# A change to a kernel

A Trainium2 kernel in raw Bass. Each change is traced through the code before it is run; then its result is given, and at the end why.

## The inputs

From the reference program:

~~~python
kernel_name = 'mk_vit_tower_d1_tok_img768_r4_e944db'
~~~

The reference program's inputs, by name, type and shape:

~~~text
x: float32 [64, 4, 96, 96]
L0_tok_ln1_g: float32 [4096]
L0_tok_ln1_b: float32 [4096]
L0_tok_W_proj: float32 [4096, 192]
L0_tok_b_proj: float32 [192]
L0_tok_ln2_g: float32 [192]
L0_tok_ln2_b: float32 [192]
L0_attn_theta: float32 [96]
L0_attn_W_combine: float32 [192, 96]
L0_ffn_router_w: float32 [8, 192]
L0_ffn_Wg: float32 [8, 768, 192]
L0_ffn_Wu: float32 [8, 768, 192]
L0_ffn_Wd: float32 [8, 192, 768]
~~~

## The kernel

This version passes the check below. Parts that the changes do not touch are left out, as marked.

~~~python
import math
from contextlib import ExitStack
import concourse.bass as bass
from concourse import mybir
def vit_tower(nc, x, ln1_g, ln1_b, w_proj, b_proj, ln2_g, ln2_b, theta, w_comb, router,
              w_exp, out, slot_x, pair_y):
    f32 = mybir.dt.float32
    f16 = mybir.dt.float16
    bf16 = mybir.dt.bfloat16
    i32 = mybir.dt.int32
    u32 = mybir.dt.uint32
    ALU = mybir.AluOpType
    ACT = mybir.ActivationFunctionType
    AX = mybir.AxisListType.X
    TILES, P, KT, TOK = x.shape
    D = w_proj.shape[1]
    D2 = D - P
    KD = KT * P
    SEQ = 9
    IMGS = TOK // SEQ
    NTOK = out.shape[0]
    LAST = NTOK - (TILES - 1) * TOK
    Q = theta.shape[0]
    HEADS = 12
    DK = Q // HEADS
    HB = 4
    HA = HEADS // HB
    DX = DK + 1
    E, _, EW = w_exp.shape
    HID = 768
    W2 = 2 * HID
    BLK = 256
    STEPS = HID // BLK
    HT = BLK // P
    CHUNK = P
    CHUNKS = (2 * NTOK + E * (CHUNK - 1)) // CHUNK
    ROW = D + (P - D2) + 1
    NP = 4
    PW = EW // NP
    STAGES = 3
    GROUPS = [(0, 3), (3, 5)]
    EPS = 1e-5
    BIG = 512.0
    MAGIC = 1.5 * 2.0 ** 23
    TWO_PI_A = 6.28125
    TWO_PI_B = 2 * math.pi - TWO_PI_A
    RSQRT_SEED = float(0x5F3759DF)
    EARLY = 4
    def spread(ap, dim, n):
        shape = list(ap.shape)
        shape[dim] = n
        return ap.broadcast_to(shape)
    ctx = ExitStack()
    with ctx:
        def sb(name, shape, dt=f32):
            return ctx.enter_context(nc.sbuf_tensor(name, shape, dt))
        def sem(name):
            return ctx.enter_context(nc.semaphore(name))
        experts = sb("experts", [P, E * EW])
        flat = experts[:, :]
        hi_w = flat.bitcast(f16)
        lo_w = flat.bitcast(bf16)
        at = EARLY * EW
        gw = flat[:, at:at + KT * (D + 1)].rearrange("p (k d) -> p k d", k=KT)
        at += KT * (D + 1)
        xbuf = flat[:, at:at + 2 * KT * TOK].rearrange("p (b k t) -> p b k t", b=2, k=KT)
        at += 2 * KT * TOK
        GS = 4
        NG = KT // GS
        sq = flat[:, at:at + 2 * GS * TOK].rearrange("p (b k t) -> p b k t", b=2, k=GS)
        at += 2 * GS * TOK
        def carve(size, dt=f32):
            nonlocal at
            at += size
            assert at <= E * EW
            return flat[:, at - size:at].bitcast(dt)
        diff = carve(P, i32)
        part = carve(TOK, i32)
        imgd = carve(TOK, i32).rearrange("p (i r) -> p i r", i=IMGS)
        mask_f = carve(3 * TOK).rearrange("p (a t) -> p a t", a=3)
        csum = carve(2 * D).rearrange("p (a d) -> p a d", a=2)
        ssq = carve(2 * TOK).rearrange("p (a t) -> p a t", a=2)
        blank = carve(ROW - 1)
        spare_pair = carve(CHUNKS, i32)
        theta_b = carve(Q)
        e_iota_i = carve(E, i32)
        c_iota_i = carve(CHUNKS * E, i32).rearrange("p (c e) -> p c e", e=E)
# ... lines 88 to 92 left out
        ones = sb("ones", [P, P])
# ... lines 94 to 96 left out
        before = sb("before", [P, P], bf16)
# ... lines 98 to 106 left out
        bproj_b = sb("bproj_b", [P, D])
# ... lines 108 to 112 left out
        c1 = sb("c1", [P, D])
        c2 = sb("c2", [P, D])
# ... lines 115 to 123 left out
        h1 = sb("h1", [P, TILES, D])
        qx = sb("qx", [P, TILES, HEADS, DX])
        qh = sb("qh", [P, 2, 3, Q], f16)
        QAB = 3 * 2 * HEADS * 4 * DK // 2
        PRB = HB * HA * TOK
        ANG = 3 * 3 * Q
        shared = sb("shared", [P, QAB + PRB + ANG])
        qab = shared[:, 0:QAB].bitcast(f16).rearrange("p (t s h r d) -> p t s h r d", t=3, s=2, h=HEADS, r=4)
        probs = shared[:, QAB:QAB + PRB].rearrange("p (b a t) -> p b a t", b=HB, a=HA)
        ang = shared[:, QAB + PRB:QAB + PRB + ANG].rearrange("p (i t q) -> p i t q", i=3, t=3)
        TP = TOK + 1
        qabT = sb("qabT", [P, 2 * HA, TP], f16)
        rden = sb("rden", [P, 3, HEADS])
# ... lines 137 to 161 left out
        def reuse_shared(words, dt=f32):
            nonlocal at2
            at2 += words
            assert at2 <= QAB + PRB + ANG
            return shared[:, at2 - words:at2].bitcast(dt)
# ... lines 167 to 170 left out
        hid = reuse_shared(2 * BLK).rearrange("p (j n) -> p j n", j=2)
        hh = reuse_shared(BLK, f16).rearrange("p (j h t) -> p j h t", j=2, h=HT)
        hl = reuse_shared(BLK, bf16).rearrange("p (j h t) -> p j h t", j=2, h=HT)
        yc = reuse_shared(2 * D).rearrange("p (j d) -> p j d", j=2)
        got = yy
        BANK = 512
        ps = ctx.enter_context(nc.psum_tensor("ps", [P, 8 * BANK], f32))
        def pcol(b, off, n, rows=P):
            return ps[0:rows, b * BANK + off:b * BANK + off + n]
        ps_qT = pcol(7, 0, BANK).bitcast(f16)
        def emb_at(t):
            return t * 256 if t < GROUPS[0][1] else 2 * BANK + (t - GROUPS[0][1]) * 256
        def ssq_at(t):
            return BANK + 256 + t if t < GROUPS[0][1] else 2 * BANK + 460 + t - GROUPS[0][1]
        w_in = [sem(f"w_in{j}") for j in range(4)]
        x0_in = [sem(f"x0_in{j}") for j in range(4)]
        x_in = [sem("x_in0"), sem("x_in1")]
# ... lines 188 to 197 left out
        csum_ready = sem("csum_ready")
        c_bcast = sem("c_bcast")
        sq_ready = sem("sq_ready")
        sq_used = sem("sq_used")
        ssq_ready = sem("ssq_ready")
        ssq_done = sem("ssq_done")
# ... lines 204 to 236 left out
        act_ready = sem("act_ready")
        hid_ready = sem("hid_ready")
# ... lines 239 to 242 left out
        y_ready = sem("y_ready")
# ... lines 244 to 249 left out
        N_CONSTS = 7 * 16
        KC = KT // 4
        def wait_x(eng, t, j):
            if t == 0:
                eng.wait_ge(x0_in[j], 16)
            else:
                eng.wait_ge(x_in[t % 2], 16 * ((t + 1) // 2))
        block = ctx.enter_context(nc.Block())
        @block.sync
        def _(sp):
            def load_x(t):
                if t >= 2:
                    sp.wait_ge(tok_done, t - 1)
                    sp.wait_ge(sq_ready, NG * (t - 1))
                sp.dma_start(xbuf[:, t % 2], x[t]).then_inc(x_in[t % 2], 16)
            def load_piece(n):
                e, j = divmod(n, NP)
                k = n % STAGES
                if n >= STAGES:
                    sp.wait_ge(split_done, n - STAGES + 1)
                sp.dma_start(stage[:, k, :], w_exp[e, :, j * PW:(j + 1) * PW]).then_inc(stage_in[k], 16)
            sp.dma_start(gcol[:, :], ln1_g).then_inc(gain_in, 16)
            wsrc = w_proj.rearrange("(p k) d -> p k d", p=P)
            for j in range(4):
                ks = slice(j * KC, (j + 1) * KC)
                sp.dma_start(wraw[:, ks, :], wsrc[:, ks, :]).then_inc(w_in[j], 16)
                sp.dma_start(xbuf[:, 0, ks, :], x[0, :, ks, :]).then_inc(x0_in[j], 16)
            sp.dma_start(bcol[:, :], ln1_b).then_inc(bias_in, 16)
            for dst, src in ((theta_b, theta), (ln2g_b, ln2_g), (ln2b_b, ln2_b), (bproj_b, b_proj)):
                sp.dma_start(dst[:, :], spread(src.rearrange("(o n) -> o n", o=1), 0, P)).then_inc(consts_in, 16)
            sp.dma_start(wcomb[:, :], w_comb).then_inc(consts_in, 16)
            sp.dma_start(rt1[:, :], router[0:P, :]).then_inc(consts_in, 16)
            sp.dma_start(rt2[:, :], router[P:D, :]).then_inc(consts_in, 16)
            load_x(1)
            for n in range(0, 3):
                load_piece(n)
            load_x(2)
            for n in range(3, 7):
                load_piece(n)
            load_x(3)
            for n in range(7, 11):
                load_piece(n)
            load_x(4)
            sp.wait_ge(pool_consts, 1)
            slots = slot_x.rearrange("(c p) w -> p c w", p=CHUNK)
            sp.dma_start(slots[:, :, 0:ROW - 1], spread(blank[:, :].rearrange("p (o w) -> p o w", o=1), 1, CHUNKS)).then_inc(blank_out, 16)
            sp.dma_start(slots[:, :, ROW - 1:ROW].bitcast(i32), spare_pair[:, :].rearrange("p (c o) -> p c o", o=1),
                         allow_slow_non_contiguous=True).then_inc(blank_out, 16)
            for n in range(11, NP * E):
                load_piece(n)
            sp.wait_ge(scattered, 16 * 2 * TILES)
            def load_chunk(c, j, reuse):
                if reuse:
                    sp.wait_ge(y_out[j % 2], 8 * (c - j) + (16 * (j // 2) - 16))
                sp.dma_start(xc[:, j, :], slot_x[bass.ts(c, CHUNK), :]).then_inc(xc_in[j], 16)
# ... lines 305 to 322 left out
        def _(pool):
            steps = [0]
            def link(ins):
                steps[0] += 1
                ins.then_inc(pchain, 1)
                pool.wait_ge(pchain, steps[0])
            g = nc.gpsimd
            g.memset(ones[:, :], 1.0)
            g.memset(halfpi[:, :], math.pi / 2)
            g.memset(blank[:, :], 0.0)
            g.memset(ones_b[:, :], 1.0)
            g.memset(qx[:, :, :, :], 1.0)
            for c in range(CHUNKS // 2):
                g.memset(pow8[:, :, c:c + 1], 8.0 ** c)
            link(g.iota(diff[:, :], pattern=[[-1, P]], base=0, channel_multiplier=1))
            for b in range(HB):
                r = slice(32 * b, 32 * b + 32)
                link(g.iota(part[r, :], pattern=[[0, TOK]], base=0, channel_multiplier=1))
                link(g.iota(imgd[r, :, :], pattern=[[1, IMGS], [0, SEQ]], base=0, channel_multiplier=-1))
            g.iota(e_iota_i[:, :], pattern=[[1, E]], base=0, channel_multiplier=0)
            g.iota(c_iota_i[:, :, :], pattern=[[1, CHUNKS], [0, E]], base=0, channel_multiplier=0)
            g.iota(m_iota_i[:, :, :], pattern=[[0, E], [CHUNK, TILES]], base=0, channel_multiplier=0)
            for t in range(TILES):
                for k in range(2):
                    g.iota(xs[:, t, k, ROW - 1:ROW].bitcast(i32), pattern=[[0, 1]], base=k * NTOK + t * TOK, channel_multiplier=1)
            g.iota(validi[:, :], pattern=[[TOK, TILES]], base=0, channel_multiplier=1)
            g.iota(spare_pair[:, :], pattern=[[CHUNK, CHUNKS]], base=2 * NTOK, channel_multiplier=1).then_inc(pool_consts, 1)
            for t in range(TILES):
                if t >= 2:
                    pool.wait_ge(ssq_done, t - 1)
                acc = ssq[:, t % 2, :]
                for j in range(NG):
                    n = NG * t + j
                    pool.wait_ge(sq_ready, n + 1)
                    s = sq[:, n % 2]
                    link(g.tensor_tensor(s[:, 0:2], s[:, 0:2], s[:, 2:4], ALU.add))
                    if j == 0:
                        g.tensor_tensor(acc, s[:, 0], s[:, 1], ALU.add).then_inc(sq_used, 1)
                    else:
                        link(g.tensor_tensor(s[:, 0], s[:, 0], s[:, 1], ALU.add))
                        g.tensor_tensor(acc, acc, s[:, 0], ALU.add).then_inc(sq_used, 1)
                    pool.wait_ge(sq_used, n + 1)
                pool.sem_inc(ssq_ready, 1)
            pool.wait_ge(blank_out, 32)
            pool.wait_ge(xs_ready, 2)
            pool.wait_ge(pos_ready, 1)
            for t in range(TILES):
                rows = TOK if t < TILES - 1 else LAST
                for k in range(2):
                    pool.indirect_dma_start(
                        out=slot_x, out_offset=bass.IndirectOffsetOnAxis(ap=posi[0:rows, k, t:t + 1], axis=0),
                        in_=xs[0:rows, t, k, :], in_offset=None).then_inc(scattered, 16)
            for c in range(CHUNKS):
                pool.wait_ge(y_ready, c + 1)
                pool.indirect_dma_start(
                    out=pair_y, out_offset=bass.IndirectOffsetOnAxis(ap=xc[:, c % 4, ROW - 1:ROW].bitcast(u32), axis=0),
                    in_=yc[:, c % 2, :], in_offset=None).then_inc(y_out[c % 2], 16)
        @block.scalar
        def _(sc):
            a = nc.scalar
            def squares(t):
                for j in range(NG):
                    n = NG * t + j
                    wait_x(sc, t, j * GS // KC)
                    if n >= 2:
                        sc.wait_ge(sq_used, n - 1)
                    a.activation(sq[:, n % 2], xbuf[:, t % 2, j * GS:(j + 1) * GS, :], ACT.Square).then_inc(sq_ready, 1)
            def high_part(n):
                e, j = divmod(n, NP)
                to = 2 * e * EW + j * PW
                if n == NP * 2:
                    sc.wait_ge(csum_ready, 1)
                if n == NP * EARLY:
                    sc.wait_ge(tok_done, TILES)
                    sc.wait_ge(ssq_done, TILES)
                    sc.wait_ge(blank_out, 32)
                sc.wait_ge(stage_in[n % STAGES], 16 * (n // STAGES + 1))
                a.copy(hi_w[:, to:to + PW], stage[:, n % STAGES, :]).then_inc(hi_done, 1)
            def cosine(n, dst, src):
                sc.wait_ge(abs_ready, n + 1)
                a.activation(dst, src, ACT.Sin, bias=halfpi[0:TOK, 0:1], scale=-1.0).then_inc(cos_ready, 1)
            def attend(t):
                sc.wait_ge(qT_done, t + 1)
                a.copy(qabT[:, :, 0:TOK], ps_qT[:, 0:2 * HA * TP].rearrange("p (g t) -> p g t", t=TP)[:, :, 0:TOK]).then_inc(qT_ready, 1)
                sc.wait_ge(scores_done, t + 1)
                if t >= 1:
                    sc.wait_ge(pv_done, t)
                a.activation(probs[0:TOK].rearrange("p b a t -> p b (a t)"),
                             ps[0:TOK, 3 * BANK:7 * BANK].rearrange("p (b n) -> p b n", b=HB)[:, :, 0:HA * TOK],
                             ACT.Exp, scale=DK ** -0.5).then_inc(probs_ready, 1)
            def after(g):
                t0, t1 = GROUPS[g]
                n = t1 - t0
                sc.wait_ge(oT_done, g + 1)
                a.copy(oT[:, 0:n, :], pcol(1, 0, n * TOK, Q).rearrange("p (t c) -> p t c", t=n)).then_inc(oT_ready, 1)
                sc.wait_ge(xn_ready, g + 1)
                sc.wait_ge(xnT_done, g + 1)
                a.copy(xnT[:, 0, 0:n, :], pcol(5, 0, n * TOK).rearrange("p (t c) -> p t c", t=n))
                a.copy(xnT[0:D2, 1, 0:n, :], pcol(6, 0, n * TOK, D2).rearrange("p (t c) -> p t c", t=n)).then_inc(xnT_ready, 1)
# ... lines 422 to 424 left out
                    last = a.copy(xs[0:TOK, t0:t1, k, D:ROW - 1], xs[0:TOK, t0:t1, 0, P:D])
                last.then_inc(xs_ready, 1)
            sc.wait_ge(pool_consts, 1)
            squares(0)
            cosine(0, ctheta[0:TOK, :], ang[0:TOK, 0, 0, :])
            squares(1)
            for n in range(0, 4):
                high_part(n)
            squares(2)
            for n in range(4, 8):
                high_part(n)
            squares(3)
            squares(4)
            cosine(1, ang[0:TOK, 1], ang[0:TOK, 0])
            attend(0)
            for n in range(8, 12):
                high_part(n)
            attend(1)
            attend(2)
# ... lines 444 to 452 left out
            after(1)
            sc.wait_ge(gap_ready, 1)
            a.activation(gexp[:, :], gap[:, :], ACT.Exp).then_inc(gexp_ready, 1)
            for n in range(20, NP * E):
                high_part(n)
            def silu(n, s):
                sc.wait_ge(gu_done, n + 1)
                if not (isinstance(n, int) and n < 2):
                    sc.wait_ge(hid_ready, n - 1)
                a.activation(act[:, s % 2, :], pcol(s % 4, 0, BLK), ACT.Silu).then_inc(act_ready, 1)
            def hidden_high(n, s):
                sc.wait_ge(hidT_done, n + 1)
                a.copy(hh[:, s % 2], pcol(4 + s % 2, 0, BLK).rearrange("p (h t) -> p h t", h=HT)).then_inc(hh_ready, 1)
            def rows_high(c, j):
                sc.wait_ge(xcT_done, c + 1)
                a.copy(x1h[:, j % 2], pcol(7, 0, 2 * CHUNK).rearrange("p (k t) -> p k t", k=2)).then_inc(xh_ready, 1)
            def round4(first, last, c0, n0):
                for s in range(4 * STEPS):
                    j, r = divmod(s, STEPS)
                    silu(n0 + s, s)
                    if not (first and s == 0):
                        hidden_high(n0 + (s - 1), s - 1)
                    if r == 1 and not (last and j == 3):
                        rows_high(c0 + (j + 1), j + 1)
# ... lines 477 to 483 left out
        def _(dve):
            v = nc.vector
            steps = [0]
            def link(ins):
                steps[0] += 1
                ins.then_inc(vchain, 1)
                dve.wait_ge(vchain, steps[0])
            def low_part(n):
                e, j = divmod(n, NP)
                to = 2 * e * EW + j * PW
                dve.wait_ge(hi_done, n + 1)
                v.tensor_tensor(lo_w[:, to + EW:to + EW + PW], stage[:, n % STAGES, :], hi_w[:, to:to + PW], ALU.subtract).then_inc(split_done, 1)
            def rsqrt(var, t0, t1):
                vv, y, w = (rs[0:TOK, i, t0:t1] for i in (1, 0, 2))
                link(v.tensor_scalar(vv, var, 1.0, EPS, ALU.mult, ALU.add))
                link(v.tensor_scalar(rsi[0:TOK, t0:t1], vv.bitcast(i32), -0.5, RSQRT_SEED, ALU.mult, ALU.add))
                at = rsi[0:TOK, t0:t1].bitcast(f32)
                for _ in range(3):
                    link(v.scalar_tensor_tensor(w, at, -0.5, at, ALU.mult, ALU.mult))
                    link(v.tensor_tensor(w, w, vv, ALU.mult))
                    link(v.scalar_tensor_tensor(y, w, 1.5, at, ALU.add, ALU.mult))
                    at = y
            def normalize(dst, src, t0, t1):
                for t in range(t0, t1):
                    last = v.bn_stats(bns[0:TOK, t, :], src(t))
                link(last)
                for t in range(t0, t1):
                    last = v.bn_aggr(mv[0:TOK, t, :], bns[0:TOK, t, :])
                link(last)
                rsqrt(mv[0:TOK, t0:t1, 1], t0, t1)
                for t in range(t0, t1):
                    d = dst(t)
                    last = v.tensor_scalar(d, src(t)[:, 0:d.shape[1]], mv[0:TOK, t, 0:1], rs[0:TOK, 0, t:t + 1], ALU.subtract, ALU.mult)
                return last
            def reduce_angle(src, dst):
                link(v.tensor_scalar(dst(0), src, 1 / (2 * math.pi), MAGIC, ALU.mult, ALU.add))
                v.tensor_scalar(dst(1), dst(0), MAGIC, -TWO_PI_A, ALU.subtract, ALU.mult)
                link(v.tensor_scalar(dst(2), dst(0), MAGIC, -TWO_PI_B, ALU.subtract, ALU.mult))
                link(v.tensor_tensor(dst(0), dst(1), src, ALU.add))
                link(v.tensor_tensor(dst(1), dst(0), dst(2), ALU.add))
                v.scalar_tensor_tensor(dst(0), dst(1), -1.0, dst(1), ALU.mult, ALU.max).then_inc(abs_ready, 1)
            dve.wait_ge(gain_in, 16)
            v.memset(gw[:, :, D:D + 1], 1.0)
# ... lines 527 to 551 left out
            dve.wait_ge(bias_in, 16)
            v.tensor_reduce(csum[:, 0, :], gw[:, :, 0:D].rearrange("p k d -> p d k"), AX, ALU.add)
            link(v.tensor_tensor(wraw, wraw, spread(bcol[:, :].rearrange("p (k o) -> p k o", o=1), 2, D), ALU.mult))
            v.tensor_reduce(csum[:, 1, :], wraw.rearrange("p k d -> p d k"), AX, ALU.add).then_inc(csum_ready, 1)
            for n in range(0, 8):
                low_part(n)
            dve.wait_ge(c_bcast, 1)
            v.tensor_copy(c1[:, :], pcol(7, 0, D))
            link(v.tensor_tensor(c2[:, :], pcol(7, D, D), bproj_b[:, :], ALU.add))
            def front(g):
                t0, t1 = GROUPS[g]
                n = t1 - t0
                dve.wait_ge(tok_done, t1)
                dve.wait_ge(ssq_done, t1)
                nm, msq, var = (small[0:TOK, i, t0:t1] for i in range(3))
                emb = ps[0:TOK, emb_at(t0):emb_at(t0) + n * 256].rearrange("p (t c) -> p t c", c=256)
                link(v.tensor_scalar(nm, emb[:, :, D], -1.0 / KD, None, ALU.mult))
                link(v.tensor_tensor(msq, nm, nm, ALU.mult))
                link(v.scalar_tensor_tensor(var, ps[0:TOK, ssq_at(t0):ssq_at(t0) + n], 1.0 / KD, msq, ALU.mult, ALU.subtract))
                rsqrt(var, t0, t1)
                for t in range(t0, t1):
                    last = v.scalar_tensor_tensor(y0[0:TOK, t, :], c1[0:TOK, :], small[0:TOK, 0, t:t + 1], emb[:, t - t0, 0:D], ALU.mult, ALU.add)
                link(last)
                for t in range(t0, t1):
                    last = v.scalar_tensor_tensor(y1[0:TOK, t, :], y0[0:TOK, t, :], rs[0:TOK, 0, t:t + 1], c2[0:TOK, :], ALU.mult, ALU.add)
                link(last)
                link(normalize(lambda t: y0[0:TOK, t, :], lambda t: y1[0:TOK, t, :], t0, t1))
                row = lambda w: spread(w[0:TOK, :].rearrange("p (o d) -> p o d", o=1), 1, n)
                link(v.tensor_tensor(y1[0:TOK, t0:t1, :], y0[0:TOK, t0:t1, :], row(ln2g_b), ALU.mult))
                link(v.tensor_tensor(h0[0:TOK, t0:t1, :], y1[0:TOK, t0:t1, :], row(ln2b_b), ALU.add))
                link(normalize(lambda t: y0[0:TOK, t, 0:Q], lambda t: h0[0:TOK, t, :], t0, t1))
                reduce_angle(y0[0:TOK, t0:t1, 0:Q], lambda i: ang[0:TOK, i, 0:n, :])
                dve.wait_ge(cos_ready, g + 2)
                qg = qx[0:TOK, t0:t1, :, 0:DK]
                v.tensor_tensor(qg, ang[0:TOK, 1, 0:n, :].rearrange("p t (h d) -> p t h d", d=DK),
                                spread(ctheta[0:TOK, :].rearrange("p (o h d) -> p o h d", o=1, d=DK), 1, n), ALU.mult).then_inc(q_ready, 1)
                dve.wait_ge(q_ready, g + 1)
                if g:
                    dve.wait_ge(qT_done, t0)
                link(v.tensor_copy(qh[0:TOK, 0, 0:n, :].rearrange("p t (h d) -> p t h d", d=DK), qg))
                v.tensor_tensor(qh[0:TOK, 1, 0:n, :].rearrange("p t (h d) -> p t h d", d=DK), qg,
                                qh[0:TOK, 0, 0:n, :].rearrange("p t (h d) -> p t h d", d=DK), ALU.subtract).then_inc(qhl_ready, 1)
                dve.wait_ge(qhl_ready, g + 1)
                for t in range(n):
                    for side in range(2):
                        for part_n in range(2):
                            src = spread(qh[0:TOK, part_n, t, :].rearrange("p (h o d) -> p h o d", o=1, d=DK), 2, 2)
                            dst = qab[0:TOK, t, side]
                            dst = dst[:, :, part_n:4:2, :] if side == 0 else dst[:, :, 2 * part_n:2 * part_n + 2, :]
                            last = v.tensor_copy(dst, src)
                    last.then_inc(qab_ready, 1)
            def middle(g):
                t0, t1 = GROUPS[g]
                n = t1 - t0
                dve.wait_ge(pv_done, t1)
                pv = pcol(2 * g, 0, n * HEADS * DX, TOK).rearrange("p (h d) -> p h d", d=DX)
                rd = rden[0:TOK, 0:n, :].rearrange("p t h -> p (t h)")
                link(v.reciprocal(rd, pv[:, :, DK]))
                v.tensor_tensor(o[0:TOK, 0:n, :].rearrange("p t (h d) -> p (t h) d", d=DK), pv[:, :, 0:DK],
                                spread(rd.rearrange("p (h o) -> p h o", o=1), 2, DK), ALU.mult).then_inc(o_ready, 1)
                dve.wait_ge(proj_done, g + 1)
                link(v.tensor_tensor(h1[0:TOK, t0:t1, :], h0[0:TOK, t0:t1, :],
                                     ps[0:TOK, 3 * BANK:3 * BANK + n * 256].rearrange("p (t c) -> p t c", c=256)[:, :, 0:D], ALU.add))
                normalize(lambda t: xs[0:TOK, t, 0, 0:D], lambda t: h1[0:TOK, t, :], t0, t1).then_inc(xn_ready, 1)
            def choose(g):
                t0, t1 = GROUPS[g]
                n = t1 - t0
                dve.wait_ge(logits_done, g + 1)
                v.tensor_copy(logit[0:TOK, t0:t1, :], pcol(7, 0, n * E, TOK).rearrange("p (t e) -> p t e", e=E)).then_inc(logits_read, 1)
                dve.wait_ge(logits_read, g + 1)
                for t in range(t0, t1):
                    last = v.max(top[0:TOK, t, :], logit[0:TOK, t, :])
                link(last)
                for t in range(t0, t1):
                    last = v.max_index(topi[0:TOK, t, :], top[0:TOK, t, :], logit[0:TOK, t, :])
                link(last)
                link(v.tensor_copy(topf[0:TOK, t0:t1, :], topi[0:TOK, t0:t1, :]))
            front(0)
            for n in range(8, 12):
                low_part(n)
            middle(0)
            choose(0)
# ... lines 634 to 673 left out
            def gate(n, s):
                dve.wait_ge(act_ready, n + 1)
                if not (isinstance(n, int) and n < 2):
                    dve.wait_ge(hidT_done, n - 1)
                v.tensor_tensor(hid[:, s % 2, :], act[:, s % 2, :], pcol(s % 4, BLK, BLK), ALU.mult).then_inc(hid_ready, 1)
            def hidden_low(n, s):
                dve.wait_ge(hh_ready, n + 1)
                v.tensor_tensor(hl[:, s % 2], pcol(4 + s % 2, 0, BLK).rearrange("p (h t) -> p h t", h=HT), hh[:, s % 2],
                                ALU.subtract).then_inc(hidT_ready, 1)
            def rows_low(c, j):
                dve.wait_ge(xh_ready, c + 1)
                v.tensor_tensor(x1l[:, j % 2, :], pcol(7, 0, CHUNK), x1h[:, j % 2, 0, :], ALU.subtract)
                v.tensor_tensor(x1h[D2:P, j % 2, 1, :], ps[D2:P, 7 * BANK + CHUNK:7 * BANK + 2 * CHUNK], x1h[D2:P, j % 2, 1, :],
                                ALU.subtract).then_inc(xcT_ready, 1)
            def finish(c, j, reuse):
                dve.wait_ge(down_done, c + 1)
                if reuse:
                    dve.wait_ge(y_out[j % 2], 8 * (c - j) + 16 * (j // 2))
                v.tensor_copy(yc[:, j % 2, :], pcol(6, 0, D)).then_inc(y_ready, 1)
            def round4(first, last, c0, n0):
                for s in range(4 * STEPS):
                    j, r = divmod(s, STEPS)
                    gate(n0 + s, s)
                    if not (first and s == 0):
                        hidden_low(n0 + (s - 1), s - 1)
                    if r == 1 and not (last and j == 3):
                        rows_low(c0 + (j + 1), j + 1)
                    if r == 2 and not (first and j == 0):
                        if j == 0:
                            dve.wait_ge(down_done, c0)
                            dve.wait_ge(y_out[1], 8 * c0 - 16)
                            v.tensor_copy(yc[:, 1, :], pcol(6, 0, D)).then_inc(y_ready, 1)
                        else:
                            finish(c0 + (j - 1), j - 1, not (first and j - 1 < 2))
            rows_low(0, 0)
            round4(True, False, 0, 0)
# ... lines 710 to 719 left out
            for t in range(TILES):
                rows = TOK if t < TILES - 1 else LAST
                v.scalar_tensor_tensor(h0[0:rows, t, :], got[0:rows, 1, t, :], wsel[0:rows, 1, t:t + 1], h1[0:rows, t, :], ALU.mult, ALU.add).then_inc(res_ready, 1)
        @block.tensor
        def _(pe):
            mm = nc.tensor.matmul
            tr = nc.tensor.transpose
            def embed(t, k0, k1):
                dst = ps[0:TOK, emb_at(t):emb_at(t) + D + 1]
                for k in range(k0, k1):
                    if k % KC == 0 and (t == 0 or k == 0):
                        wait_x(pe, t, k // KC)
                        if t == 0:
                            pe.wait_ge(gw_ready, k // KC + 1)
                    last = mm(dst, xbuf[:, t % 2, k, :], gw[:, k, :], start=k == 0, stop=k == KT - 1)
                if k1 == KT:
                    last.then_inc(tok_done, 1)
            def square_sums(g):
                for t in range(*GROUPS[g]):
                    pe.wait_ge(ssq_ready, t + 1)
                    mm(ps[0:TOK, ssq_at(t):ssq_at(t) + 1], ssq[:, t % 2, :], ones[:, 0:1], start=True, stop=True).then_inc(ssq_done, 1)
            def turn_queries(t, i):
                pe.wait_ge(qab_ready, t + 1)
                if t >= 1:
                    pe.wait_ge(qT_ready, t)
                for side in range(2):
                    for a in range(HA):
                        j = side * HA + a
                        src = qab[0:TOK, i, side, a * HB:(a + 1) * HB].rearrange("p h r d -> p (h r d)")
                        last = tr(ps_qT[:, j * TP:j * TP + TOK], src, ident_h[0:TOK, 0:TOK])
                last.then_inc(qT_done, 1)
            def scores(t):
                pe.wait_ge(qT_ready, t + 1)
                for b in range(HB):
                    r = slice(32 * b, 32 * b + 32)
                    dst = ps[0:TOK, (3 + b) * BANK:(3 + b) * BANK + HA * TOK]
                    mm(dst, mask[r, 0, :], spread(mask[r, 1:2, :], 1, HA), start=True, stop=False)
                    for a in range(HA):
                        last = mm(dst[:, a * TOK:(a + 1) * TOK], qabT[r, a, 0:TOK], qabT[r, HA + a, 0:TOK], start=False, stop=a == HA - 1)
                last.then_inc(scores_done, 1)
            def weigh(t, i, g):
                pe.wait_ge(probs_ready, t + 1)
                for h in range(HEADS):
                    a, b = divmod(h, HB)
                    c = (2 * g) * BANK + (i * HEADS + h) * DX
                    last = mm(ps[0:TOK, c:c + DX], probs[0:TOK, b, a, :], qx[0:TOK, t, h, :], start=True, stop=True)
                last.then_inc(pv_done, 1)
            def project(g):
                t0, t1 = GROUPS[g]
                pe.wait_ge(o_ready, g + 1)
                for i in range(t1 - t0):
                    last = tr(pcol(1, i * TOK, TOK, Q), o[0:TOK, i, :], ident[0:TOK, 0:TOK])
                last.then_inc(oT_done, 1)
                pe.wait_ge(oT_ready, g + 1)
                for i in range(t1 - t0):
                    last = mm(ps[0:TOK, 3 * BANK + i * 256:3 * BANK + i * 256 + D], oT[:, i, :], wcomb[:, :], start=True, stop=True)
                last.then_inc(proj_done, 1)
            def turn_normed(g):
                t0, t1 = GROUPS[g]
                pe.wait_ge(xn_ready, g + 1)
                for i in range(t1 - t0):
                    tr(pcol(5, i * TOK, TOK), xs[0:TOK, t0 + i, 0, 0:P], ident[0:TOK, 0:TOK])
                    last = tr(pcol(6, i * TOK, TOK, D2), xs[0:TOK, t0 + i, 0, P:D], ident[0:TOK, 0:TOK])
                last.then_inc(xnT_done, 1)
            def route(g):
                t0, t1 = GROUPS[g]
                pe.wait_ge(xnT_ready, g + 1)
                for i in range(t1 - t0):
                    mm(pcol(7, i * E, E, TOK), xnT[:, 0, i, :], rt1[:, :], start=True, stop=False)
                    last = mm(pcol(7, i * E, E, TOK), xnT[0:D2, 1, i, :], rt2[:, :], start=False, stop=True)
                last.then_inc(logits_done, 1)
            embed(0, 0, KT)
            embed(1, 0, KT)
            pe.wait_ge(csum_ready, 1)
            mm(pcol(7, 0, 2 * D), ones[:, :], csum[:, :, :].rearrange("p a d -> p (a d)"), start=True, stop=True).then_inc(c_bcast, 1)
            embed(2, 0, KT)
            square_sums(0)
            embed(3, 0, KT)
            CUT = [0, 4, 8, 12, 16, 20, 24, 28, 32]
            pe.wait_ge(vec_consts, 1)
            pe.wait_ge(consts_in, N_CONSTS)
            for t in range(3):
                turn_queries(t, t)
                embed(4, CUT[2 * t], CUT[2 * t + 1])
                scores(t)
                embed(4, CUT[2 * t + 1], CUT[2 * t + 2])
                weigh(t, t, 0)
            embed(4, CUT[6], CUT[7])
            project(0)
            embed(4, CUT[7], CUT[8])
            square_sums(1)
            turn_normed(0)
            route(0)
            for t in range(3, 5):
# ... lines 814 to 830 left out
            TOP = 8 ** (CHUNKS // 2) - 1
            for k in range(2):
                pe.reg_mov(word[k], pe.value_load(wordsi[0:1, k:k + 1], min_val=0, max_val=TOP))
            def turn_rows(c, j):
                pe.wait_ge(xc_in[j % 4], 4 * (c - j % 4) + 16)
                if not (isinstance(c, int) and c == 0):
                    pe.wait_ge(xcT_ready, c)
                tr(pcol(7, 0, CHUNK), xc[:, j % 4, 0:P], ident[:, :])
                tr(pcol(7, CHUNK, CHUNK), xc[:, j % 4, P:P + CHUNK], ident[:, :]).then_inc(xcT_done, 1)
            def part_w(which, off, col, n):
                return (hi_w if which == 0 else lo_w)[:, bass.ds(off + (which * EW + col), n)]
            def gate_up(n, s, off):
                if not (isinstance(n, int) and n < 4):
                    pe.wait_ge(hid_ready, n - 3)
                j, r = divmod(s, STEPS)
                dst = pcol(s % 4, 0, 2 * BLK)
                k1, k2 = 2 * BLK * r, W2 + 2 * BLK * r
                mm(dst, x1h[:, j % 2, 0, :], part_w(0, off, k1, 2 * BLK), start=True, stop=False)
                mm(dst, x1h[:, j % 2, 0, :], part_w(1, off, k1, 2 * BLK), start=False, stop=False)
                mm(dst, x1l[:, j % 2, :], part_w(0, off, k1, 2 * BLK), start=False, stop=False)
                mm(dst, x1h[:, j % 2, 1, :], part_w(0, off, k2, 2 * BLK), start=False, stop=False)
                mm(dst, x1h[:, j % 2, 1, :], part_w(1, off, k2, 2 * BLK), start=False, stop=True).then_inc(gu_done, 1)
            def turn_hidden(n, s):
                pe.wait_ge(hid_ready, n + 1)
                if not (isinstance(n, int) and n < 2):
                    pe.wait_ge(hidT_ready, n - 1)
                for h in range(HT):
                    last = tr(pcol(4 + s % 2, h * P, P), hid[:, s % 2, h * P:(h + 1) * P], ident[:, :])
                last.then_inc(hidT_done, 1)
            def down(c, n, s, off):
                pe.wait_ge(hidT_ready, n + 1)
                r = s % STEPS
                if r == 0 and not (isinstance(c, int) and c == 0):
                    pe.wait_ge(y_ready, c)
                for h in range(HT):
                    k = r * HT + h
                    col = 2 * W2 + k * D
                    end = k == STEPS * HT - 1
                    mm(pcol(6, 0, D), hh[:, s % 2, h, :], part_w(0, off, col, D), start=k == 0, stop=False)
                    mm(pcol(6, 0, D), hh[:, s % 2, h, :], part_w(1, off, col, D), start=False, stop=False)
                    last = mm(pcol(6, 0, D), hl[:, s % 2, h, :], part_w(0, off, col, D), start=False, stop=end)
                if r == STEPS - 1:
                    last.then_inc(down_done, 1)
            def offset(k):
                return pe.snap(offs[k], min_val=0, max_val=(E - 1) * 2 * EW)
            def round4(first, last, c0, n0):
                for s in range(4 * STEPS):
                    j, r = divmod(s, STEPS)
                    if r == 0:
                        w0 = pe.snap(word[0], min_val=0, max_val=TOP)
                        pe.reg_mov(offs[j % 2], ((w0 >> (3 * j)) & 7) * (2 * EW))
                    off = offset(j % 2)
                    if r == 0:
                        pe.wait_ge(xcT_ready, c0 + (j + 1))
                    gate_up(n0 + s, s, off)
                    if not (first and s < 1):
                        turn_hidden(n0 + (s - 1), s - 1)
                    if r == 1 and not (last and j == 3):
                        turn_rows(c0 + (j + 1), j + 1)
                    if not (first and s < 2):
                        jd = (s - 2) // STEPS
                        down(c0 + jd, n0 + (s - 2), s - 2, offset(jd % 2))
                w0 = pe.snap(word[0], min_val=0, max_val=TOP)
                w1 = pe.snap(word[1], min_val=0, max_val=TOP)
                pe.reg_mov(word[0], (w0 >> 12) | ((w1 & 4095) << 12))
                pe.reg_mov(word[1], w1 >> 12)
            turn_rows(0, 0)
            pe.wait_ge(split_done, NP * E)
            round4(True, False, 0, 0)
            with pe.Fori(1, CHUNKS // 4 - 1) as i:
                round4(False, False, 4 * i, i * (4 * STEPS))
            round4(False, True, CHUNKS - 4, (CHUNKS - 4) * STEPS)
            S = CHUNKS * STEPS
# ... lines 904 to 906 left out
def kernel(x, L0_tok_ln1_g, L0_tok_ln1_b, L0_tok_W_proj, L0_tok_b_proj, L0_tok_ln2_g, L0_tok_ln2_b,
# ... lines 908 to 911 left out
    P, PATCH, SEQ, IMGS, TILES, BLK = 128, 32, 9, 13, 5, 256
    x = np.asarray(x)
    B, C, H, W = x.shape
    tok = x.reshape(B, C, H // PATCH, PATCH, W // PATCH, PATCH).transpose(0, 2, 4, 3, 5, 1).reshape(B * SEQ, -1)
    K = tok.shape[1]
    KT = K // P
    TOK = IMGS * SEQ
# ... lines 919 to 922 left out
    E, HID, D = Wg.shape
# ... lines 924 to 937 left out
    args = [nc.dram_tensor(k, a.shape, mybir.dt.from_np(a.dtype), kind="ExternalInput").ap() for k, a in ins.items()]
    n_tok = B * SEQ
    chunks = (2 * n_tok + E * (P - 1)) // P
    args.append(nc.dram_tensor("out", (n_tok, D), mybir.dt.float32, kind="ExternalOutput").ap())
    args.append(nc.dram_tensor("slot_x", (chunks * P, 2 * P + 1), mybir.dt.float32, kind="Internal").ap())
    args.append(nc.dram_tensor("pair_y", (2 * n_tok + chunks * P, D), mybir.dt.float32, kind="Internal").ap())
# ... lines 944 to 947 left out
~~~

## The check

Each version is built for the chip and then run in the instruction-level simulator with its race detector on. The run must end, and the outputs must be finite and agree with the reference within bounds. A version can fail by a data race, a semaphore race, a deadlock, NaN or inf, wrong values, a read of memory that it has not written, or a refusal by the build. The simulator fills memory that was never written with NaN and refuses most reads of bytes that still belong to an earlier tile.

## Change 1, to the kernel above

~~~diff
--- before.py
+++ after.py
@@ -69,6 +69,8 @@
         NG = KT // GS
         sq = flat[:, at:at + 2 * GS * TOK].rearrange("p (b k t) -> p b k t", b=2, k=GS)
         at += 2 * GS * TOK
+        ssq = flat[:, at:at + 2 * GS * TOK].rearrange("p (b k t) -> p b k t", b=2, k=GS)
+        at += 2 * GS * TOK
         def carve(size, dt=f32):
             nonlocal at
             at += size
@@ -78,8 +80,6 @@
         part = carve(TOK, i32)
         imgd = carve(TOK, i32).rearrange("p (i r) -> p i r", i=IMGS)
         mask_f = carve(3 * TOK).rearrange("p (a t) -> p a t", a=3)
-        csum = carve(2 * D).rearrange("p (a d) -> p a d", a=2)
-        ssq = carve(2 * TOK).rearrange("p (a t) -> p a t", a=2)
         blank = carve(ROW - 1)
         spare_pair = carve(CHUNKS, i32)
         theta_b = carve(Q)
@@ -130,6 +130,7 @@
         shared = sb("shared", [P, QAB + PRB + ANG])
         qab = shared[:, 0:QAB].bitcast(f16).rearrange("p (t s h r d) -> p t s h r d", t=3, s=2, h=HEADS, r=4)
         probs = shared[:, QAB:QAB + PRB].rearrange("p (b a t) -> p b a t", b=HB, a=HA)
+        csum = h1[:, 0:2, :]
         ang = shared[:, QAB + PRB:QAB + PRB + ANG].rearrange("p (i t q) -> p i t q", i=3, t=3)
         TP = TOK + 1
         qabT = sb("qabT", [P, 2 * HA, TP], f16)
@@ -177,11 +178,12 @@
         ps = ctx.enter_context(nc.psum_tensor("ps", [P, 8 * BANK], f32))
         def pcol(b, off, n, rows=P):
             return ps[0:rows, b * BANK + off:b * BANK + off + n]
+        Y_BANKS = (3, 6)
         ps_qT = pcol(7, 0, BANK).bitcast(f16)
         def emb_at(t):
             return t * 256 if t < GROUPS[0][1] else 2 * BANK + (t - GROUPS[0][1]) * 256
         def ssq_at(t):
-            return BANK + 256 + t if t < GROUPS[0][1] else 2 * BANK + 460 + t - GROUPS[0][1]
+            return 7 * BANK + 400 + t
         w_in = [sem(f"w_in{j}") for j in range(4)]
         x0_in = [sem(f"x0_in{j}") for j in range(4)]
         x_in = [sem("x_in0"), sem("x_in1")]
@@ -284,10 +286,8 @@
             for n in range(0, 3):
                 load_piece(n)
             load_x(2)
-            for n in range(3, 7):
-                load_piece(n)
             load_x(3)
-            for n in range(7, 11):
+            for n in range(3, 6):
                 load_piece(n)
             load_x(4)
             sp.wait_ge(pool_consts, 1)
@@ -295,7 +295,7 @@
             sp.dma_start(slots[:, :, 0:ROW - 1], spread(blank[:, :].rearrange("p (o w) -> p o w", o=1), 1, CHUNKS)).then_inc(blank_out, 16)
             sp.dma_start(slots[:, :, ROW - 1:ROW].bitcast(i32), spare_pair[:, :].rearrange("p (c o) -> p c o", o=1),
                          allow_slow_non_contiguous=True).then_inc(blank_out, 16)
-            for n in range(11, NP * E):
+            for n in range(6, NP * E):
                 load_piece(n)
             sp.wait_ge(scattered, 16 * 2 * TILES)
             def load_chunk(c, j, reuse):
@@ -348,21 +348,14 @@
             g.iota(validi[:, :], pattern=[[TOK, TILES]], base=0, channel_multiplier=1)
             g.iota(spare_pair[:, :], pattern=[[CHUNK, CHUNKS]], base=2 * NTOK, channel_multiplier=1).then_inc(pool_consts, 1)
             for t in range(TILES):
-                if t >= 2:
-                    pool.wait_ge(ssq_done, t - 1)
-                acc = ssq[:, t % 2, :]
-                for j in range(NG):
+                acc = ssq[:, t % 2]
+                for j in range(1, NG):
                     n = NG * t + j
                     pool.wait_ge(sq_ready, n + 1)
-                    s = sq[:, n % 2]
-                    link(g.tensor_tensor(s[:, 0:2], s[:, 0:2], s[:, 2:4], ALU.add))
-                    if j == 0:
-                        g.tensor_tensor(acc, s[:, 0], s[:, 1], ALU.add).then_inc(sq_used, 1)
-                    else:
-                        link(g.tensor_tensor(s[:, 0], s[:, 0], s[:, 1], ALU.add))
-                        g.tensor_tensor(acc, acc, s[:, 0], ALU.add).then_inc(sq_used, 1)
-                    pool.wait_ge(sq_used, n + 1)
-                pool.sem_inc(ssq_ready, 1)
+                    added = (NG - 1) * t + j
+                    g.tensor_tensor(acc, acc, sq[:, added % 2], ALU.add).then_inc(sq_used, 1)
+                    pool.wait_ge(sq_used, added)
+                g.tensor_tensor(acc[:, 0:2], acc[:, 0:2], acc[:, 2:4], ALU.add).then_inc(ssq_ready, 1)
             pool.wait_ge(blank_out, 32)
             pool.wait_ge(xs_ready, 2)
             pool.wait_ge(pos_ready, 1)
@@ -380,13 +373,16 @@
         @block.scalar
         def _(sc):
             a = nc.scalar
-            def squares(t):
-                for j in range(NG):
+            def squares(t, j0, j1):
+                for j in range(j0, j1):
                     n = NG * t + j
                     wait_x(sc, t, j * GS // KC)
-                    if n >= 2:
-                        sc.wait_ge(sq_used, n - 1)
-                    a.activation(sq[:, n % 2], xbuf[:, t % 2, j * GS:(j + 1) * GS, :], ACT.Square).then_inc(sq_ready, 1)
+                    if j == 0 and t >= 2:
+                        sc.wait_ge(ssq_done, t - 1)
+                    if j > 0 and (NG - 1) * t + j > 2:
+                        sc.wait_ge(sq_used, (NG - 1) * t + j - 2)
+                    dst = ssq[:, t % 2] if j == 0 else sq[:, ((NG - 1) * t + j) % 2]
+                    a.activation(dst, xbuf[:, t % 2, j * GS:(j + 1) * GS, :], ACT.Square).then_inc(sq_ready, 1)
             def high_part(n):
                 e, j = divmod(n, NP)
                 to = 2 * e * EW + j * PW
@@ -425,19 +421,17 @@
                     last = a.copy(xs[0:TOK, t0:t1, k, D:ROW - 1], xs[0:TOK, t0:t1, 0, P:D])
                 last.then_inc(xs_ready, 1)
             sc.wait_ge(pool_consts, 1)
-            squares(0)
+            squares(0, 0, NG)
             cosine(0, ctheta[0:TOK, :], ang[0:TOK, 0, 0, :])
-            squares(1)
-            for n in range(0, 4):
-                high_part(n)
-            squares(2)
-            for n in range(4, 8):
-                high_part(n)
-            squares(3)
-            squares(4)
+            for t in range(1, TILES):
+                for j in range(0, NG, 4):
+                    squares(t, j, j + 4)
+                    if t > 1 and j:
+                        for n in range(3 * (t - 2), 3 * (t - 1)):
+                            high_part(n)
             cosine(1, ang[0:TOK, 1], ang[0:TOK, 0])
             attend(0)
-            for n in range(8, 12):
+            for n in range(9, 12):
                 high_part(n)
             attend(1)
             attend(2)
@@ -459,7 +453,7 @@
                 sc.wait_ge(gu_done, n + 1)
                 if not (isinstance(n, int) and n < 2):
                     sc.wait_ge(hid_ready, n - 1)
-                a.activation(act[:, s % 2, :], pcol(s % 4, 0, BLK), ACT.Silu).then_inc(act_ready, 1)
+                a.activation(act[:, s % 2, :], pcol(s % 3, 0, BLK), ACT.Silu).then_inc(act_ready, 1)
             def hidden_high(n, s):
                 sc.wait_ge(hidT_done, n + 1)
                 a.copy(hh[:, s % 2], pcol(4 + s % 2, 0, BLK).rearrange("p (h t) -> p h t", h=HT)).then_inc(hh_ready, 1)
@@ -553,7 +547,7 @@
             v.tensor_reduce(csum[:, 0, :], gw[:, :, 0:D].rearrange("p k d -> p d k"), AX, ALU.add)
             link(v.tensor_tensor(wraw, wraw, spread(bcol[:, :].rearrange("p (k o) -> p k o", o=1), 2, D), ALU.mult))
             v.tensor_reduce(csum[:, 1, :], wraw.rearrange("p k d -> p d k"), AX, ALU.add).then_inc(csum_ready, 1)
-            for n in range(0, 8):
+            for n in range(0, 6):
                 low_part(n)
             dve.wait_ge(c_bcast, 1)
             v.tensor_copy(c1[:, :], pcol(7, 0, D))
@@ -627,7 +621,9 @@
                 link(last)
                 link(v.tensor_copy(topf[0:TOK, t0:t1, :], topi[0:TOK, t0:t1, :]))
             front(0)
-            for n in range(8, 12):
+            for n in range(6, 9):
+                low_part(n)
+            for n in range(9, 12):
                 low_part(n)
             middle(0)
             choose(0)
@@ -675,7 +671,7 @@
                 dve.wait_ge(act_ready, n + 1)
                 if not (isinstance(n, int) and n < 2):
                     dve.wait_ge(hidT_done, n - 1)
-                v.tensor_tensor(hid[:, s % 2, :], act[:, s % 2, :], pcol(s % 4, BLK, BLK), ALU.mult).then_inc(hid_ready, 1)
+                v.tensor_tensor(hid[:, s % 2, :], act[:, s % 2, :], pcol(s % 3, BLK, BLK), ALU.mult).then_inc(hid_ready, 1)
             def hidden_low(n, s):
                 dve.wait_ge(hh_ready, n + 1)
                 v.tensor_tensor(hl[:, s % 2], pcol(4 + s % 2, 0, BLK).rearrange("p (h t) -> p h t", h=HT), hh[:, s % 2],
@@ -689,7 +685,7 @@
                 dve.wait_ge(down_done, c + 1)
                 if reuse:
                     dve.wait_ge(y_out[j % 2], 8 * (c - j) + 16 * (j // 2))
-                v.tensor_copy(yc[:, j % 2, :], pcol(6, 0, D)).then_inc(y_ready, 1)
+                v.tensor_copy(yc[:, j % 2, :], pcol(Y_BANKS[j % 2], 0, D)).then_inc(y_ready, 1)
             def round4(first, last, c0, n0):
                 for s in range(4 * STEPS):
                     j, r = divmod(s, STEPS)
@@ -702,7 +698,7 @@
                         if j == 0:
                             dve.wait_ge(down_done, c0)
                             dve.wait_ge(y_out[1], 8 * c0 - 16)
-                            v.tensor_copy(yc[:, 1, :], pcol(6, 0, D)).then_inc(y_ready, 1)
+                            v.tensor_copy(yc[:, 1, :], pcol(Y_BANKS[1], 0, D)).then_inc(y_ready, 1)
                         else:
                             finish(c0 + (j - 1), j - 1, not (first and j - 1 < 2))
             rows_low(0, 0)
@@ -734,10 +730,11 @@
                     last = mm(dst, xbuf[:, t % 2, k, :], gw[:, k, :], start=k == 0, stop=k == KT - 1)
                 if k1 == KT:
                     last.then_inc(tok_done, 1)
-            def square_sums(g):
-                for t in range(*GROUPS[g]):
-                    pe.wait_ge(ssq_ready, t + 1)
-                    mm(ps[0:TOK, ssq_at(t):ssq_at(t) + 1], ssq[:, t % 2, :], ones[:, 0:1], start=True, stop=True).then_inc(ssq_done, 1)
+            def square_sum(t):
+                pe.wait_ge(ssq_ready, t + 1)
+                for i in range(2):
+                    last = mm(ps[0:TOK, ssq_at(t):ssq_at(t) + 1], ssq[:, t % 2, i, :], ones[:, 0:1], start=i == 0, stop=i == 1)
+                last.then_inc(ssq_done, 1)
             def turn_queries(t, i):
                 pe.wait_ge(qab_ready, t + 1)
                 if t >= 1:
@@ -789,12 +786,13 @@
                     last = mm(pcol(7, i * E, E, TOK), xnT[0:D2, 1, i, :], rt2[:, :], start=False, stop=True)
                 last.then_inc(logits_done, 1)
             embed(0, 0, KT)
-            embed(1, 0, KT)
-            pe.wait_ge(csum_ready, 1)
-            mm(pcol(7, 0, 2 * D), ones[:, :], csum[:, :, :].rearrange("p a d -> p (a d)"), start=True, stop=True).then_inc(c_bcast, 1)
-            embed(2, 0, KT)
-            square_sums(0)
-            embed(3, 0, KT)
+            for t in range(1, 4):
+                embed(t, 0, KT // 2)
+                square_sum(t - 1)
+                embed(t, KT // 2, KT)
+                if t == 2:
+                    pe.wait_ge(csum_ready, 1)
+                    mm(pcol(7, 0, 2 * D), ones[:, :], csum.rearrange("p a d -> p (a d)"), start=True, stop=True).then_inc(c_bcast, 1)
             CUT = [0, 4, 8, 12, 16, 20, 24, 28, 32]
             pe.wait_ge(vec_consts, 1)
             pe.wait_ge(consts_in, N_CONSTS)
@@ -802,12 +800,14 @@
                 turn_queries(t, t)
                 embed(4, CUT[2 * t], CUT[2 * t + 1])
                 scores(t)
+                if t == 0:
+                    square_sum(3)
                 embed(4, CUT[2 * t + 1], CUT[2 * t + 2])
                 weigh(t, t, 0)
             embed(4, CUT[6], CUT[7])
             project(0)
             embed(4, CUT[7], CUT[8])
-            square_sums(1)
+            square_sum(4)
             turn_normed(0)
             route(0)
             for t in range(3, 5):
@@ -840,10 +840,10 @@
             def part_w(which, off, col, n):
                 return (hi_w if which == 0 else lo_w)[:, bass.ds(off + (which * EW + col), n)]
             def gate_up(n, s, off):
-                if not (isinstance(n, int) and n < 4):
-                    pe.wait_ge(hid_ready, n - 3)
+                if not (isinstance(n, int) and n < 3):
+                    pe.wait_ge(hid_ready, n - 2)
                 j, r = divmod(s, STEPS)
-                dst = pcol(s % 4, 0, 2 * BLK)
+                dst = pcol(s % 3, 0, 2 * BLK)
                 k1, k2 = 2 * BLK * r, W2 + 2 * BLK * r
                 mm(dst, x1h[:, j % 2, 0, :], part_w(0, off, k1, 2 * BLK), start=True, stop=False)
                 mm(dst, x1h[:, j % 2, 0, :], part_w(1, off, k1, 2 * BLK), start=False, stop=False)
@@ -858,17 +858,18 @@
                     last = tr(pcol(4 + s % 2, h * P, P), hid[:, s % 2, h * P:(h + 1) * P], ident[:, :])
                 last.then_inc(hidT_done, 1)
             def down(c, n, s, off):
+                y = pcol(Y_BANKS[s // STEPS % 2], 0, D)
                 pe.wait_ge(hidT_ready, n + 1)
                 r = s % STEPS
-                if r == 0 and not (isinstance(c, int) and c == 0):
-                    pe.wait_ge(y_ready, c)
+                if r == 0 and not (isinstance(c, int) and c < 2):
+                    pe.wait_ge(y_ready, c - 1)
                 for h in range(HT):
                     k = r * HT + h
                     col = 2 * W2 + k * D
                     end = k == STEPS * HT - 1
-                    mm(pcol(6, 0, D), hh[:, s % 2, h, :], part_w(0, off, col, D), start=k == 0, stop=False)
-                    mm(pcol(6, 0, D), hh[:, s % 2, h, :], part_w(1, off, col, D), start=False, stop=False)
-                    last = mm(pcol(6, 0, D), hl[:, s % 2, h, :], part_w(0, off, col, D), start=False, stop=end)
+                    mm(y, hh[:, s % 2, h, :], part_w(0, off, col, D), start=k == 0, stop=False)
+                    mm(y, hh[:, s % 2, h, :], part_w(1, off, col, D), start=False, stop=False)
+                    last = mm(y, hl[:, s % 2, h, :], part_w(0, off, col, D), start=False, stop=end)
                 if r == STEPS - 1:
                     last.then_inc(down_done, 1)
             def offset(k):
~~~

### Trace

1. Hunks in order.
- `ssq` becomes `[P,2,4,TOK]` in `flat`.
- `csum` leaves the carve area and becomes `h1[:, 0:2, :]`.
- `Y_BANKS = (3, 6)` is added, and `ssq_at` moves to bank 7, columns 400+t.
- SP: the order becomes x2, x3, pieces 3-5, x4, blanks, pieces 6 on.
- Pool: whole-group adds into `acc`, then one halving add that increments `ssq_ready`.
- ACT: `squares(t, j0, j1)` writes group 0 straight into `ssq`. `high_part` 0-8 are spread over tiles 2-4, and 9-11 follow `attend(0)`.
- ACT and DVE: silu and gate use banks s%3.
- DVE: `low_part` 0-5 come before `c_bcast`, 6-11 after `front(0)`; the y copies use Y_BANKS.
- PE: `square_sum(0)` to `square_sum(3)` run in mid-embed, the csum matmul follows `embed(2)`, `gate_up` uses three banks, and `down` uses two.

2. Space. CUT gives KT=32, so NG=8 and KC=8. ROW=257, and D=192 and DK=8 fit the layouts. EW=2*1536+6*192=4224; with E=8 the region is 33792 words. Running sum: 16896+6176+7488+936+936=32432. Adding diff 128, part 117, imgd 117, mask_f 351, blank 256, spare_pair 16, theta 96, e_iota 8 and c_iota 128 gives 33649. That leaves 143 words for lines 88-92, which are left out. `m_iota_i` (40) and `validi` (5) would fit, so no printed line overflows. The total cannot be formed.

3. `csum` in `h1`. DVE writes both halves with `tensor_reduce`, and a `link` between them makes the first complete before `csum_ready`. `h1` is next written in `middle(0)`, after `c_bcast` was waited on, so the PE read is finished. The slice is contiguous, so `p (a d)` is legal. Closed on the printed lines.

4. The sq ring. Tile 0: ACT j=0 writes ssq[0]; j=1 writes sq[1], j=2 writes sq[0], and j=3 has m=3, waits `sq_used` 1 and writes sq[1]. Pool's added=1 reads sq[1], and its increment makes `sq_used` 1. Tile 1, j=1: m=8, sq[0], wait 6 (m=6 was the last user of sq[0]). Tile 4, j=7: m=35, wait 33, sq[1]. Pool waits `sq_ready` 8t+j+1, which also covers group 0. Each in-place add is followed by `wait_ge(sq_used, added)`, so the halving add reads finished data, and its halves do not overlap.

5. Reuse of ssq. ACT at tile 2, j=0 waits `ssq_done` 1; tile 3 waits 2 and tile 4 waits 3. PE increments only on the second of its two matmuls, and these complete in order. The region's overwrite at n=16 still waits `ssq_done` 5, so this buffer holds.

6. Could the SP order deadlock? load_x(2): `tok_done` 1, `sq_ready` 8. load_x(3): 2 and 16. Pieces 3-5 need `split_done` 1-3, from high 0-2, which follow squares(2). load_x(4): 3 and 24, both reachable. Pieces 6-8 need `split_done` 4-6, and DVE does low 0-5 before `c_bcast`. high(8) waits `csum_ready`, which comes before the lows on DVE. cosine(1) follows high(8), so `front(0)` gets `cos_ready` 2. Piece 9 needs `split_done` 7, from low(6) after front(0), and high(9) sits after `attend(0)`. PE `square_sum(0)` needs only squares(0) and Pool. No cycle.

7. Accumulation bits. `square_sum(1)` runs inside embed(2) (bank 1) and `square_sum(2)` inside embed(3) (bank 2); sums go to bank 7, so `start=True` clears no open group. The csum matmul covers columns 0-383 and sums use 400-404. qT uses 6*118 halves = 354 words. Data survive.

8. Expert phase. gate_up(3) into bank 0 waits `hid_ready` 1, n=13 waits 11 and n=47 waits 45: always step n-3 gated. A round has 12 steps, so s%3 stays aligned. For `down`, s-2=-2 gives -2//3=-1 and parity 1, bank 6, matching the DVE copy of the odd chunk c0-1. Chunk 2 waits `y_ready` 1, meaning chunk 0 was copied; chunk 15 waits 14. Bank 3 is outside 0-2, 4-5 and 7. The tails at 710-719 and 904-906 are left out.

9. Who else touches bank 7 while sums are written there? `square_sum(3)` follows `scores(0)`, which waited `qT_ready` 1; that comes after front(0)'s reads and ACT's copy. Ordered. `square_sum(4)` comes before route(0), and front(1)'s read follows choose(0), which waits `logits_done`. Ordered.

10. `square_sum(2)` against c1/c2. After the csum matmul, PE runs `embed(3, 0, 16)` and then writes bank 7 column 402 for partitions 0-116. DVE waits `c_bcast` 1 and reads `pcol(7, 0, D)` and `pcol(7, D, D)` on all 128 partitions. Does PE wait on those reads? Its wait is `ssq_ready` 3, from Pool tile 2, from ACT squares(2): no DVE copy in it. In the other direction, does DVE reach the reads only after `square_sum(2)`? low_part(5) needs high(5), which needs squares(3); that waits `ssq_done` 2 and Pool's tile-3 adds, not `ssq_done` 3. The first wait on 3 on ACT is squares(4), after high(5). Piece 5 is queued before load_x(4), so `tok_done` 3 does not enter either. The pair is unordered.

11. Does it matter with disjoint columns? The Trainium skill's PSUM page says two engines on one bank and quadrant collide even at disjoint columns, and that the guard must be by bank. Before the change, group-0 sums went to bank 1, and bank 7's next writer was `turn_queries`, behind `qab_ready`, so these reads were covered. In typical timing DVE arrives much later than `square_sum(2)`, so an actual overlap in time may not occur; an ordering-based detector would still report it.

12. Weighing. Rings, counters, the y banks and the load order close. What remains is one unordered pair in bank 7: the tile-2 sum written by PE against the c1/c2 reads on DVE. No value fault or hang precedes it. The forecast is a PSUM bank race, with real doubt over whether the detector judges disjoint columns by order or by overlap in time.

Verdict before the run: it fails with a data race (chance of passing: 42 in 100).

### Result

The version failed with a data race.

~~~text
PsumBankConflict: PSUM bank conflict (core 0): DVE READ(ps) and the earlier PE WRITE(ps) both use PSUM bank 7, partitions 0-31, and nothing orders them: the earlier instruction is PE instruction #119 and engine DVE is only synchronized with PE instructions through #101.
Prior Instruction I-1921 :  PE Matmult out=[dt.float32@ps_set+3986:[[4096, 117], [1, 1]]] in=[dt.float32@ones_set:[[128, 128], [1, 1]], dt.float32@experts_set+31613:[[33792, 128], [1, 117]]] start_tensor_calc=False stop_tensor_calc=True tile_size=(128, 128) tile_position=(0, 0)  update:S[ssq_done]++1
Current Instruction I-1008 : DVE TensorCopy wait:S[c_bcast]>=1 out=[dt.float32@c1_set:[[192, 128], [1, 192]]] in=[dt.float32@ps_set+3584:[[4096, 128], [1, 192]]] 
~~~

## Trying a fix

Step 10 found this. `ps_set+3986` is 3584+402, the tile 2 sum in bank 7, and +3584 is the `c1` read, guarded only by `c_bcast`. Waiting there for `ssq_done` 3 orders both reads; `front(0)` waits for that count anyway.

~~~diff
--- before.py
+++ after.py
@@ -551,4 +551,5 @@
                 low_part(n)
             dve.wait_ge(c_bcast, 1)
+            dve.wait_ge(ssq_done, 3)
             v.tensor_copy(c1[:, :], pcol(7, 0, D))
             link(v.tensor_tensor(c2[:, :], pcol(7, D, D), bproj_b[:, :], ALU.add))
~~~

`square_sum(2)` finishes before the `c1` and `c2` reads, and `square_sum(3)` comes behind `qab_ready`, after them. The third sum needs x3, squares(2) and Pool, none of which waits for a later DVE step, so no cycle appears. No space or counter changes. The remaining risk is a fault that the first one hid, above all in the expert phase or its left-out tails. Chance of passing: 85 in 100.

The patched version passed the check.

The run confirms that the added wait closes the conflict and the check found no second fault behind it; the patched version was not run on a chip. The patch cures the fault and keeps every part of the change. It gives up one possible overlap: the `c1` and `c2` reads can no longer run before the tile-2 sum in mid `embed(3)`. A PE wait for those reads before `square_sum(2)` would also order the pair; it would need a signal that DVE gives after them, and it was not run.

## Why change 1 failed

The deciding rule is on the Trainium skill's PSUM page: accesses are guarded by bank and quadrant, not by address. The columns are disjoint, so no value is overwritten, but the bank is shared. Before the change the group-0 sums stood in bank 1, and bank 7's next writer, `turn_queries`, waited for `qab_ready`. On a chip an overlap in time would raise `PSUM_COLLISION` and can spoil the read; whether these two overlap there is not run.

The trace in hindsight. The forecast before the first run was right. Steps 10 and 11 decided it and hold: neither direction is ordered, and the bank rule applies at disjoint columns. Recounted, these also hold: 33649 words with 143 left, `sq_used` waits 1, 6 and 33, `ssq_done` waits 1 to 3, and 354 words for qT.

The open doubt was whether the detector judges disjoint columns by order; the message says "nothing orders them", so it does. Step 11's "In typical timing DVE arrives much later" was a guess; the message shows only that PE came earlier. Step 2 rested on lines left out, and step 8 left its tails open. The patched version builds, which settles the space, and its passing run brought no fault out of those tails.

To carry over. When small PSUM results move into a bank that another engine also uses, list that engine's reads and writes in the same bank and 32-partition quadrants, and find the wait that orders each against the new write; disjoint columns do not replace it.
